# A change to a kernel

A Trainium2 kernel in raw Bass for eight cores. Each change is traced through the code before it is run; then its result is given, and at the end why.

## The inputs

From the reference program:

~~~python
kernel_name = 'mk_sandwich_d1_jaxref_2048_5f0d7f'
def setup_inputs(seed: int = 0):
    np.random.seed(seed)
    _w = jnp.asarray
    def _L0_attn_setup():
        import jax, jax.numpy as jnp
        import numpy as np
        import math
        D = 256
        N = 2048
        B = 8
        N_PLUS_1 = 2048
        key = jax.random.key(seed)
        k1, k2, k3, k4, k5 = jax.random.split(key, 5)
        scale = 1.0 / math.sqrt(D)
        return {'Z_in': jax.random.normal(k1, (B, D + 1, N), dtype=jnp.float32), 'A_l': jax.random.normal(k2, (D, D), dtype=jnp.float32) * scale, 'r_l': jax.random.normal(k3, (1,), dtype=jnp.float32), 'B_l': jax.random.normal(k4, (D, D), dtype=jnp.float32) * scale, 'C_l': jax.random.normal(k5, (D, D), dtype=jnp.float32) * scale}
    _L0_attn_in = _L0_attn_setup()
    def _L0_ffn_setup():
        import jax, jax.numpy as jnp
        import numpy as np
        HIDDEN = 2048
        INTER = 5632
        B, S = (2, 2048)
        def _ternary(key, shape):
            return jax.random.randint(key, shape, -1, 2).astype(jnp.float32)
        key = jax.random.key(seed)
        ks = jax.random.split(key, 7)
        x = jax.random.normal(ks[0], (B, S, HIDDEN), dtype=jnp.float32)
        gate_w = _ternary(ks[1], (INTER, HIDDEN))
        up_w = _ternary(ks[2], (INTER, HIDDEN))
        down_w = _ternary(ks[3], (HIDDEN, INTER))
        gate_s = jax.random.uniform(ks[4], (INTER,), minval=0.01, maxval=0.1, dtype=jnp.float32)
        up_s = jax.random.uniform(ks[5], (INTER,), minval=0.01, maxval=0.1, dtype=jnp.float32)
        down_s = jax.random.uniform(ks[6], (HIDDEN,), minval=0.01, maxval=0.1, dtype=jnp.float32)
        return {'x': x, 'gate_w': gate_w, 'up_w': up_w, 'down_w': down_w, 'gate_s': gate_s, 'up_s': up_s, 'down_s': down_s}
    _L0_ffn_in = _L0_ffn_setup()
    _d = {
        "L0_attn_Z_in": _L0_attn_in["Z_in"],
        "L0_attn_A_l": _L0_attn_in["A_l"],
        "L0_attn_r_l": _L0_attn_in["r_l"],
        "L0_attn_B_l": _L0_attn_in["B_l"],
        "L0_attn_C_l": _L0_attn_in["C_l"],
        "L0_ffn_gate_w": _L0_ffn_in["gate_w"],
        "L0_ffn_up_w": _L0_ffn_in["up_w"],
        "L0_ffn_down_w": _L0_ffn_in["down_w"],
        "L0_ffn_gate_s": _L0_ffn_in["gate_s"],
        "L0_ffn_up_s": _L0_ffn_in["up_s"],
        "L0_ffn_down_s": _L0_ffn_in["down_s"],
    }
    _x0 = _d["L0_attn_Z_in"]
    _d["L0_attn_Z_in"] = jax.random.normal(jax.random.fold_in(jax.random.key(seed), 1), (4, 2048, 2048), dtype=_x0.dtype)
    del _x0
    return _d
~~~

## The kernel

This version passes the check below. Parts that the changes do not touch are left out, as marked.

~~~python
from contextlib import ExitStack
import numpy as np
import ml_dtypes
import concourse.bass as bass
import concourse.mybir as mybir
from concourse.bass_utils import run_bass_kernel_spmd
F32 = mybir.dt.float32
BF16 = mybir.dt.bfloat16
AF = mybir.ActivationFunctionType
ALU = mybir.AluOpType
AX = mybir.AxisListType
P = 128
D = 2048
R = 1024
DT = R // P
NT = D // P
MQ = 512
NQ = D // MQ
J = 256
II = 5632
IT = II // P
HT = D // P
EPS = 1e-5
ORD = [2, 3, 0, 1, 4, 5, 6, 7]
BLKS = [6] * 6 + [8]
BASE = [sum(BLKS[:b]) for b in range(len(BLKS))]
NB = len(BLKS)
WS = 3
HS = 10
NM = IT
# ... lines 31 to 35 left out
PROD = {1: (A11, B11), 2: (A12, B21), 3: (S4, B22), 4: (A22, T4),
        5: (S1, T1), 6: (S2, T2), 7: (S3, T3)}
FULL, HEAD, REST = range(3)
COLS = (slice(0, MQ), slice(0, MQ - P), slice(MQ - P, MQ))
EARLY = 2
C_RL, C_MK, C_OM, C_LM, C_GS, C_US = 0, 1, 9, 17, 18, 62
C_N = 106
def build_nc():
    nc = bass.Bass("TRN2", target_bir_lowering=False,
                   dynamic_dma_scratch_size=4096)
    t_x = nc.dram_tensor("x", [R, D], F32, kind="ExternalInput")
    t_xf = nc.dram_tensor("xcol", [DT - 2, P, NT, P], F32, kind="ExternalInput")
    t_xtop = nc.dram_tensor("xtop", [J, D], F32, kind="ExternalInput")
    t_bc = nc.dram_tensor("bc", [P, 3, 2, J], F32, kind="ExternalInput")
    t_cpk = nc.dram_tensor("cpk", [P, C_N], F32, kind="ExternalInput")
    t_idm = nc.dram_tensor("idm", [P, 2, P], BF16, kind="ExternalInput")
    t_gu = nc.dram_tensor("gu", [NM, P, 4, R], F32, kind="ExternalInput")
    t_dw = nc.dram_tensor("dw", [2, IT, P, 2, MQ], F32, kind="ExternalInput")
    t_ds = nc.dram_tensor("dsr", [P, D], F32, kind="ExternalInput")
    t_y = nc.dram_tensor("y", [R, D], F32, kind="ExternalOutput")
    t_mu = nc.dram_tensor("mu", [DT - 2, P], F32, kind="Internal")
    t_c21 = nc.dram_tensor("c21", [4, P, R], F32, kind="Internal")
    es = ExitStack()
    glob = ExitStack()
    def sb(name, shape, dtype=F32, stack=glob):
        return stack.enter_context(nc.sbuf_tensor(name, shape, dtype))
# ... lines 62 to 100 left out
    def views(size, *groups):
        out = []
        for group in groups:
            with ExitStack() as s:
                out.append([sb(n, sh, dt, s) for n, sh, dt in group])
        sb(f"hold{nc.sbuf_base}", [P, size // 4])
        return out
    ((vp, lc, pc), (stg,), (hdn, tmp)) = views(
# ... lines 109 to 112 left out
        [("hdn", [P, HS, R], BF16), ("tmp", [P, 4, MQ], F32)])
    ((_, bcb, amixb, gT, Xn, V, mub, _, att),
     (bop, _, acch, stage, dT),
     (x1r, junk, _, accl), (_, dwm), (_, wx, tmpe, wse)) = views(
        122880,
        [("padA", [P, 32768 // 4], F32),
         ("bcb", [P, 2, 2, J], BF16), ("amixb", [P, 2, J], BF16),
         ("gT", [P, 2, J], BF16),
         ("Xn", [P, 2, D], BF16), ("V", [P, 2, D], BF16),
         ("mub", [P, 2, P], F32), ("padD", [P, 3072 // 4], F32), ("att", [P, NT, D], BF16)],
        [("bop", [P, 7, 8, MQ], BF16), ("padH", [P, 4, R], F32),
         ("acch", [P, 4, D], F32), ("stage", [P, 2, MQ], F32),
# ... lines 125 to 128 left out
        [("padK", [P, 73728 // 4], F32), ("wx", [P, 4, R], BF16),
         ("tmpe", [P, 7, MQ], F32), ("wse", [P, EARLY, R], BF16)])
    ((xf, xT, xr), (wr, ws, sg, dwr, dS), (_, dwl), (_, dsB)) = views(
        70656,
        [("xf", [P, 3, NT, P], F32), ("xT", [P, 3, NT, P], BF16),
         ("xr", [P, 4, D], F32)],
        [("wr", [P, WS, 4, R], BF16), ("ws", [P, 2, 2, R], BF16),
# ... lines 136 to 141 left out
    ps = psum.enter_context(nc.psum_tensor("ps", [P, 8, MQ], F32))
    GB = (6, 7)
    def t0_bank(k):
        return {5: 2, 6: 1}.get(k, k % 4)
    XT_D = (0, 1, 4, 5, 6, 7)
    def xc_by(i, nt=NT - 1):
        k = XT_D.index(i)
        return 4 * k + nt // 4 + 1
    def lt_by(i):
        return a_lt, 2 * i + 2
    def sem(name):
        return es.enter_context(nc.semaphore(name))
# ... lines 154 to 163 left out
    d_y = [sem(f"d_y{k}") for k in range(4)]
    d_xf = [sem(f"d_xf{s}") for s in range(3)]
    d_mo, d_mb = sem("d_mo"), sem("d_mb")
    p_lt, a_lt, v_xc = sem("p_lt"), sem("a_lt"), sem("v_xc")
    d_wx = sem("d_wx")
    p_g, p_v, p_s, p_xt, p_m = (sem(n) for n in (
        "p_g", "p_v", "p_s", "p_xt", "p_m"))
    p_p, p_d = sem("p_p"), sem("p_d")
    v_eps, v_idle, v_own, v_mv, v_g, v_nb, v_xn, v_v, v_att = (
# ... lines 173 to 189 left out
    ATT_A = [(0, 2, 3, 5, 7), (0, 2, 4, 6), (0, 2, 4, 6), (0, 2, 4, 6)]
    def att_by(n):
        on_a = sum(p in ATT_A[q] for q in range(4) for p in range(8)
                   if 8 * q + p <= n)
        if n % 8 in ATT_A[n // 8]:
            return a_att, on_a
        return v_att, n + 1 - on_a + (n == 31)
    def pair_bank(n):
        q, p = n // 8, n % 8
        return (4, 6, 0)[n % 3 if q < 2 else (p + 1) % 2]
    MIX = [(0, 0), (0, 1), (0, 2), (1, 0), (1, 1), (0, 3), (1, 2), (1, 3)]
    MIX += [(i, q) for i in range(2, DT) for q in range(NQ)]
    MIX_N = {t: k + 1 for k, t in enumerate(MIX)}
# ... lines 203 to 205 left out
    P_EARLY = [(2, 1, FULL), (2, 2, FULL), (0, 1, FULL), (1, 1, FULL),
# ... lines 207 to 210 left out
    P_N = {t: i + 1 for i, t in enumerate(P_EARLY)}
    def pn(m, k, c=FULL):
        if (m, k, c) in P_N:
            return P_N[m, k, c]
        n = len(P_EARLY)
        if k in (1, 2):
            return n + 7 * (m - 3) + {1: 4, 2: 6}[k]
        n += 7 * (m - 2)
        if m == NM - 1:
            return n + {6: 1, 5: 2, 7: 3, 4: 4, 3: 5}[k]
        return n + {6: 1, 5: 2, 7: 3, 4: 5, 3: 7}[k]
    C_EARLY = [(0, 1, FULL), (1, 1, FULL), (0, 6, HEAD), (1, 6, HEAD),
               (2, 1, FULL), (0, 7, HEAD), (1, 7, HEAD), (0, 6, REST),
               (1, 6, REST), (0, 7, REST), (1, 7, REST)]
    C_N_EARLY = {t: i + 1 for i, t in enumerate(C_EARLY)}
    def cn(m, k, c=FULL):
        if (m, k, c) in C_N_EARLY:
            return C_N_EARLY[m, k, c]
        return len(C_EARLY) + 3 * (m - 2) + {1: 0, 6: 1, 7: 2}[k]
    def tmp_of(m, k):
        if m < EARLY or (m, k) == (EARLY, 1):
            return tmpe[:, 3 * m + {1: 0, 6: 1, 7: 2}[k], :]
        return tmp[:, (3 * (m - 2) + {1: 0, 6: 1, 7: 2}[k] - 1) % 4, :]
    J_EARLY = [(0, 2, FULL), (1, 2, FULL), (0, 7, HEAD), (1, 7, HEAD),
               (0, 3, HEAD), (1, 3, HEAD), (0, 7, REST), (1, 7, REST),
               (0, 3, REST), (1, 3, REST), (2, 2, FULL)]
    J_N = {t: i + 1 for i, t in enumerate(J_EARLY)}
    def jn(m, k, c=FULL):
        if (m, k, c) in J_N:
            return J_N[m, k, c]
        n = len(J_EARLY)
        if k == 2:
            return n + 3 * (m - 3) + 2
        n += 3 * (m - 2)
        if m == NM - 1:
            return n + {7: 1, 3: 2}[k]
        return n + {7: 1, 3: 3}[k]
    H_EARLY = [(0, 0, FULL), (1, 1, HEAD), (1, 0, HEAD), (0, 1, HEAD),
               (1, 1, REST), (1, 0, REST), (0, 1, REST)]
    H_N = {t: i + 1 for i, t in enumerate(H_EARLY)}
    def hn(gi, h, c=REST):
        if gi < 2:
            return H_N[gi, h, FULL if (gi, h) == (0, 0) else c]
        return len(H_EARLY) + 4 * (gi // 2 - 1) + {
            (0, 0): 1, (1, 1): 2, (1, 0): 3, (0, 1): 4}[(gi % 2, h)]
    def wn(m, k):
        return 3 * m + k
    TS = (T1, T2, T3, T4)
    def tn(i, t):
        return 4 * (i - 4) + TS.index(t) + 1
    def banks_of(m):
        if m < EARLY:
            return m, 2 + m
        r = 2 * (m - 2)
        return (4, 6, 7)[r % 3], (4, 6, 7)[(r + 1) % 3]
    def bank_2(m):
        return (6, 7)[m] if m < EARLY else 5
    def w_by(m):
        if m == 3:
            return d_wx, 16
        return d_w[m % WS], 16 * (m // WS + (0 if m % WS == 0 and m > 3 else 1))
    def w_of(m):
        return wx[:, :, :] if m == 3 else wr[:, m % WS, :, :]
    LI_H = {2: (0, 0), 7: (1, 1), 4: (1, 0), 3: (0, 1)}
    LAST = DT - 1
    LB = NB - 1
    def blk_of(gi):
        return next(k for k in range(NB) if gi < BASE[k] + BLKS[k])
    def w_at(m, k):
        if k == S4 and m < EARLY:
            return wse[:, m, :]
        if k in (S1, S4):
            return ws[:, m % 2, 0, :]
        if k == S2:
            return ws[:, m % 2, 1, :]
        return w_of(m)[:, k, :]
    def dw_row(gi, hc):
        k = gi - BASE[LB]
        t = dwl[:, k] if k < 6 else dwm[:, k - 6]
        return t[:, hc % 2, hc // 2, :]
    def unit(m):
        b = blk_of(m)
        n = m - BASE[b]
        return None if b == 0 or n > 3 else 4 * (b - 1) + n
    STEPS = ((A11, B11), (A12, B21), (S2, T2), (S1, T1), (S3, T3), (S4, B22),
             (A22, T4))
    UNITS = 4 * LB
    STEP_V = {0: 1, 1: 2, 2: 3, 3: 4, 4: 5, 5: 6}
    def row(tt, lo=0, hi=D):
        if tt < 4:
            t = acch[:, tt, lo:hi]
        elif hi - lo == D:
            return accl[:, :, tt - 4, :]
        else:
            t = accl[:, lo // R, tt - 4, lo % R:lo % R + hi - lo]
        return halves(t) if hi - lo == D else t
    def halves(t):
        return t.rearrange("p (d c) -> p d c", d=2)
    def sync(e):
        def load_x(i):
            dt = ORD[i]
            e.dma_start(xr[:, i % 4, :],
                        t_x.ap()[dt * P:(dt + 1) * P, :]).then_inc(
                            d_xl[i % 4], 16)
        def store_x1(i):
            dt = ORD[i]
            e.wait_ge(v_x1, i + 1)
            e.dma_start(t_y.ap()[dt * P:(dt + 1) * P, :],
                        xr[:, i % 4, :]).then_inc(d_sp[i], 16)
        for k, (lo, hi) in enumerate([(0, R), (R, D)]):
            for jt in range(2):
                e.dma_start(xr[:, 2 + jt, lo:hi],
                            t_xtop.ap()[jt * P:(jt + 1) * P, lo:hi]).then_inc(
                                d_xt[jt][k], 16)
        e.wait_ge(d_xt[0][1], 16)
        load_x(0)
        e.dma_start(idm[:, :, :], t_idm.ap()).then_inc(d_idm, 16)
        e.dma_start(cpk[:, :], t_cpk.ap()).then_inc(d_cpk, 16)
        load_x(1)
        def load_xf(k):
            if k >= 3:
                e.wait_ge(v_xc, xc_by(XT_D[k - 3]))
            e.dma_start(xf[:, k % 3, :, :], t_xf.ap()[k]).then_inc(
                d_xf[k % 3], 16)
        def mean(i):
            k = XT_D.index(i)
            dt = ORD[i]
            e.wait_ge(v_nmu, i + 1)
            e.dma_start(t_mu.ap()[k].unsqueeze(1),
                        nmu1[:, dt:dt + 1]).then_inc(d_mo, 16)
            if k >= 2:
                e.wait_ge(v_xc, xc_by(XT_D[k - 2]))
            e.wait_ge(d_mo, 16 * (k + 1))
            e.dma_start(mub[:, k % 2, :],
                        t_mu.ap()[k].partition_broadcast(P)).then_inc(d_mb, 16)
        load_xf(0)
        e.dma_start(stg[:, 2, :, :], t_bc.ap()[:, 2]).then_inc(d_amx, 16)
        load_xf(1)
        mean(0)
        e.wait_ge(v_xn, 4)
        load_x(2)
        mean(1)
        e.wait_ge(a_xn, 4)
        load_x(3)
        load_xf(2)
        load_xf(3)
        load_xf(4)
        for p in range(DT):
            if 4 <= p + 2 < DT:
                mean(p + 2)
            if 4 <= p + 3 < DT:
                e.wait_ge(d_sp[p - 1], 16)
                e.wait_ge(a_lnf, p)
                load_x(p + 3)
            if p == 3:
                load_xf(5)
            store_x1(p)
        e.wait_ge(p_p, pn(NM - 3, 3))
        e.dma_start(dsB[:, :], t_ds.ap()).then_inc(d_ds, 16)
        e.wait_ge(p_p, pn(NM - 1, 3))
        e.wait_ge(d_sp[6], 16)
        e.dma_start(x1r[:, 0, :], t_y.ap()[6 * P:7 * P, :]).then_inc(d_xo6, 16)
        e.wait_ge(d_c, 16 * UNITS)
        e.dma_start(accl[:, 0, :, :],
                    t_c21.ap().rearrange("t p c -> p t c")).then_inc(d_cl, 16)
        e.wait_ge(d_sp[7], 16)
        e.dma_start(x1r[:, 1, :], t_y.ap()[7 * P:8 * P, :]).then_inc(d_xo7, 16)
        for k in range(2):
            e.wait_ge(v_st6, k + 1)
            e.dma_start(t_y.ap()[6 * P:7 * P, k * R:(k + 1) * R],
                        row(6, k * R, (k + 1) * R)).then_inc(d_y[k], 16)
        for k in range(4):
            ks = slice(k * MQ, (k + 1) * MQ)
            e.wait_ge(v_st7, k + 1)
            e.dma_start(t_y.ap()[7 * P:8 * P, ks],
                        row(7, k * MQ, (k + 1) * MQ)).then_inc(d_y[k], 16)
        e.wait_ge(d_ya, 96)
        for k in range(4):
            e.wait_ge(d_y[k], 32 if k < 2 else 16)
    def gpsimd(e):
        def load_w(m):
            e.dma_start(w_of(m), t_gu.ap()[m]).then_inc(w_by(m)[0], 16)
        def next_w(m):
            e.wait_ge(v_w4, m + 1)
            e.wait_ge(p_p, pn(m, 4, REST if m < EARLY else FULL))
            load_w(m + 3)
        def load_dw(b, j, p):
            gi = BASE[b] + 2 * p
            e.dma_start(
                dwr[:, j, 2 * p:2 * p + 2, :, :],
                t_dw.ap()[j, gi:gi + 2].rearrange(
                    "t p d c -> p t d c")).then_inc(d_dw[j], 16)
        def load_row(k):
            dst = dwl[:, k] if k < 6 else dwm[:, k - 6]
            e.dma_start(dst, t_dw.ap()[:, BASE[LB] + k].rearrange(
                "j p d c -> p j d c")).then_inc(d_dl[k // 6], 16)
        e.wait_ge(d_xt[0][0], 16)
        e.dma_start(bcb[:, :, :, :], t_bc.ap()[:, 0:2]).then_inc(d_bc, 16)
        for m in range(3):
            e.wait_ge(v_xc, xc_by(m + 5))
            load_w(m)
        e.wait_ge(p_m, MIX_N[(LAST, 3)])
        load_w(3)
        next_w(1)
        e.wait_ge(d_sp[5], 16)
        e.wait_ge(a_lnf, 6)
        load_dw(0, 0, 0)
        load_dw(0, 0, 1)
        for m in range(2, NM):
            b = blk_of(m)
            n = m - BASE[b]
            u = unit(m)
            if b:
                if n < 2:
                    if u == 0:
                        e.wait_ge(d_sp[6], 16)
                        e.wait_ge(a_lnf, 7)
                    if n == 0:
                        load_dw(b - 1, 1, 0)
                        load_dw(b - 1, 1, 1)
                    else:
                        load_dw(b - 1, 1, 2)
                elif b < LB and n < 4:
                    e.wait_ge(p_d, 7 * (4 * b - 2))
                    if n == 2:
                        load_dw(b, 0, 0)
                        load_dw(b, 0, 1)
                    else:
                        load_dw(b, 0, 2)
                elif b == LB and n < 7:
                    e.wait_ge(p_d, 7 * (4 * b - 2) if n < 4 else 28 * b)
                    for k in {2: (0,), 3: (1,), 4: (), 5: (2, 3, 4),
                              6: (5, 6, 7)}[n]:
                        load_row(k)
            if m + 3 < NM:
                next_w(m)
            if m == 2:
                load_dw(0, 0, 2)
            if u is not None:
                e.wait_ge(a_st, u + 1)
                dst = t_c21.ap()[2 * (n % 2):2 * (n % 2) + 2, :,
                                 (n // 2) * MQ:(n // 2 + 1) * MQ].rearrange(
                                     "t p c -> p t c")
                if b == 1:
                    e.dma_start(dst, stage[:, :, :]).then_inc(d_c, 16)
                else:
                    e.dma_start(dst, stage[:, :, :],
                                accum_op=ALU.add).then_inc(d_c, 16)
        for tt in range(6):
            e.wait_ge(a_nrm, tt + 1)
            e.wait_ge(d_sp[ORD.index(tt)], 16)
            e.dma_start(halves(t_y.ap()[tt * P:(tt + 1) * P, :]), row(tt),
                        accum_op=ALU.add).then_inc(d_ya, 16)
    def tensor(e):
        def idle(n):
            for _ in range(n):
                e.matmul(ps[:, 3, :], att[:, NT - 1, 0:P],
                         att[:, NT - 1, 0:MQ], start=True, stop=True)
        def v_mm(q, banks):
            if q == 0:
                e.wait_ge(v_g, 2)
                e.wait_ge(v_xn, 1)
                e.wait_ge(a_xn, 1)
            elif q == 1:
                e.wait_ge(v_xn, 4)
                e.wait_ge(a_xn, 4)
            else:
                e.wait_ge(a_v, q)
                e.wait_ge(v_v, q)
            for jt in range(2):
                for kt in range(2):
                    t = e.matmul(
                        ps[:, banks[jt], :], gT[:, kt, jt * P:(jt + 1) * P],
                        Xn[:, kt, q * MQ:(q + 1) * MQ],
                        start=(kt == 0), stop=(kt == 1))
                t.then_inc(p_v, 1)
        def score_mm(q, nt):
            n = 8 * q + nt // 2
            bk = pair_bank(n) + nt % 2
            if nt == 0:
                e.wait_ge(a_v, q + 1)
                e.wait_ge(v_v, q + 1)
            if q == 0 and nt % 4 == 0:
                e.wait_ge(v_xn, nt // 4 + 1)
                e.wait_ge(a_xn, nt // 4 + 1)
            if nt % 2 == 0:
# ... lines 497 to 506 left out
        def t0_mm(i, q, nt):
            k = MIX_N[(i, q)] - 1
            if nt == 0:
                if i not in XT_D:
                    e.wait_ge(a_xt, i - 1)
                    e.wait_ge(v_xt, i - 1)
# ... lines 513 to 519 left out
                else:
                    e.wait_ge(*att_by(14))
            if i in XT_D and q == 0 and nt % 4 == 0:
                e.wait_ge(v_xc, xc_by(i, nt))
            if i == 0 and nt % 2 == 0:
                e.wait_ge(*att_by(8 * q + nt // 2))
            t = e.matmul(
                ps[:, t0_bank(k), :], xT[:, i % 3, nt, :],
                att[:, nt, q * MQ:(q + 1) * MQ],
                start=(nt == 0), stop=(nt == NT - 1))
            if nt == NT - 1:
                t.then_inc(p_m, 1)
        def t0(i, q):
            for nt in range(NT):
                t0_mm(i, q, nt)
# ... lines 535 to 636 left out
        def down_step(u, k):
# ... lines 638 to 666 left out
            for z in range(2):
                lo = (2 * tp + z) * P
                for p in range(3):
                    even, odd = (BASE[b] + 2 * p) % HS, (BASE[b] + 2 * p + 1) % HS
# ... lines 671 to 674 left out
                    else:
                        lhs = dS[:, (S1, S2, S4).index(ka), p, :]
                    if kb in (B11, B12):
                        rhs = dwr[:, j, 2 * p, kb // B12, :]
                    elif kb in (B21, B22):
                        rhs = dwr[:, j, 2 * p + 1, kb // B22, :]
                    else:
                        rhs = dT[:, (T1, T2, T4).index(kb), p, :]
                    at = lo + (MQ if ka in (A21, A22) else 0)
                    t = e.matmul(
                        ps[:, 2 * (k % 2) + z, :], lhs[:, at:at + P], rhs,
# ... lines 686 to 688 left out
        def down_mm(tt, gi, hc, bk):
            return e.matmul(
                ps[:, bk, :], hdn[:, gi % HS, tt * P:(tt + 1) * P],
                dw_row(gi, hc),
                start=(gi == BASE[LB]), stop=(gi == IT - 1))
        def down_needs(gi, tt):
            e.wait_ge(v_h, hn(gi, tt // 4))
            if tt == 0 and gi == BASE[LB]:
                e.wait_ge(d_dl[0], 96)
            if tt == 0 and gi == IT - 2:
                e.wait_ge(d_dl[1], 32)
# ... lines 700 to 715 left out
        for nt in range(NT):
            score_mm(1, nt)
            if nt == 11:
                v_mm(2, (2, 3))
        def spread(i, q, lo, nt):
            if nt < lo:
                return
            at = -(-(nt - lo) * NT // (NT - lo))
            to = -(-(nt + 1 - lo) * NT // (NT - lo))
            for k in range(at, to):
                t0_mm(i, q, k)
# ... lines 727 to 802 left out
            for hc in range(4):
                t = down_mm(0, gi, hc, hc)
        t.then_inc(p_d, 1)
        for tt in range(1, DT):
            for hc in range(4):
                bk = 4 * (tt % 2) + hc
                if tt == 1:
                    e.wait_ge(*((v_j, jn(NM - 2, 3)), (v_j, jn(NM - 1, 2)),
                                (v_h, hn(IT - 1, 0)),
                                (v_j, jn(NM - 1, 3)))[hc])
                elif tt == 2:
                    e.wait_ge(v_a, 6 * UNITS + 1)
                else:
                    e.wait_ge(v_p, 2 * (tt - 3) + hc // 2 + 1)
                for gi in range(BASE[LB], IT):
                    if tt == 4 and hc == 0:
                        down_needs(gi, tt)
                    t = down_mm(tt, gi, hc, bk)
                t.then_inc(p_d, 1)
    def vector(e):
        own = [0]
        def mine(ins):
            own[0] += 1
            ins.then_inc(v_own, 1)
        def settle():
            e.wait_ge(v_own, own[0])
        def chunk(i, c):
            if c == 0:
                e.wait_ge(d_xl[i % 4], 16 * (i // 4 + 1))
                if i > 0:
                    e.wait_ge(v_nmu, i)
            e.bn_stats(bn6[:, c, :],
                       xr[:, i % 4, c * MQ:(c + 1) * MQ]).then_inc(v_st, 1)
        def ends(i):
            dt = ORD[i]
            e.wait_ge(v_st, 4 * i + 4)
            mine(e.bn_aggr(mv1[:, dt, :],
                           bn6[:, :, :].rearrange("p a b -> p (a b)")))
            settle()
            e.tensor_scalar_mul(nmu1[:, dt:dt + 1], mv1[:, dt, 0:1],
                                -1.0).then_inc(v_nmu, 1)
            mine(e.tensor_scalar(e1[:, dt:dt + 1], mv1[:, dt, 1:2], EPS, EPS,
                                 ALU.add, ALU.mult))
            rl = cpk[:, C_RL:C_RL + 1]
            if dt < 2:
                if i == 2:
                    e.wait_ge(d_cpk, 16)
                e.wait_ge(a_sd, i - 1)
                mine(e.tensor_tensor(
                    sS[:, dt:dt + 1], sd1[:, dt:dt + 1],
                    cpk[:, C_OM + dt:C_OM + dt + 1], ALU.mult))
                settle()
                e.scalar_tensor_tensor(
                    sS[:, dt:dt + 1], cpk[:, C_MK + dt:C_MK + dt + 1], rl,
                    sS[:, dt:dt + 1], ALU.mult, ALU.add).then_inc(v_ss, 1)
            else:
                if i == 0:
                    e.wait_ge(d_cpk, 16)
                e.tensor_tensor(
                    sS[:, dt:dt + 1], cpk[:, C_MK + dt:C_MK + dt + 1], rl,
                    ALU.mult).then_inc(v_ss, 1)
        def v_out(q, banks):
            e.wait_ge(p_v, 2 * q + 2)
            e.tensor_copy(V[:, 1, q * MQ:(q + 1) * MQ],
                          ps[:, banks[1], :]).then_inc(v_v, 1)
        def att_out(n):
            q, p = n // 8, n % 8
            if p in ATT_A[q]:
                return
            bk = pair_bank(n)
            e.wait_ge(p_s, n + 1)
            e.tensor_scalar_max(
                att[:, 2 * p:2 * p + 2, q * MQ:(q + 1) * MQ],
                ps[:, bk:bk + 2, :], 0.0).then_inc(v_att, 1)
            if n == 31:
                e.wait_ge(v_att, att_by(n)[1] - 1)
                e.tensor_scalar(att[:, NT - 1, D - 1:D], att[:, NT - 1, D - 1:D],
                                cpk[:, C_LM:C_LM + 1], None,
                                ALU.mult).then_inc(v_att, 1)
        def xt_out(i):
            e.wait_ge(p_xt, 2 * i - 2)
            src = ps[:, 6:8, :].rearrange("p b c -> p (b c)")
            e.tensor_copy(xT[:, i % 3, 8:16, :],
                          src.rearrange("p (k c) -> p k c", c=P)).then_inc(
                              v_xt, 1)
        def center(i, quarters=(0, 1, 2, 3)):
            k = XT_D.index(i)
            e.wait_ge(d_mb, 16 * (k + 1))
            e.wait_ge(d_xf[k % 3], 16 * (k // 3 + 1))
            if i >= 3:
                e.wait_ge(p_m, MIX_N[(i - 3, 3)])
            lo, n = 4 * quarters[0], len(quarters)
            e.tensor_tensor(
                xT[:, i % 3, lo:lo + 4 * n, :],
                xf[:, k % 3, lo:lo + 4 * n, :],
                mub[:, k % 2, :].unsqueeze(1).broadcast_to([P, 4 * n, P]),
                ALU.add).then_inc(v_xc, n)
        def epi(i, q):
            dt, k = ORD[i], MIX_N[(i, q)]
            qs = slice(q * MQ, (q + 1) * MQ)
            e.wait_ge(p_m, k)
            if q == 0:
                e.wait_ge(v_ss, i + 1)
                if i == 0:
                    e.wait_ge(a_amx, 1)
                if i > 1:
                    e.wait_ge(v_x1, i - 1)
            e.scalar_tensor_tensor(
                vp[:, i % 2, qs], ps[:, t0_bank(k - 1), :], sS[:, dt:dt + 1],
                xr[:, i % 4, qs], ALU.mult, ALU.add,
                accum_out=nacc[:, dt, q:q + 1]).then_inc(v_epi, 1)
        def norm_a_sum(i):
            dt = ORD[i]
            c = slice(dt, dt + 1)
            e.wait_ge(v_epi, MIX_N[(i, 3)])
            mine(e.reduce_sum(m1s[:, c], nacc[:, dt, :], AX.X))
            settle()
            mine(e.scalar_tensor_tensor(
                va[:, c], m1s[:, c], -1.0 / (D * D), m1s[:, c],
                ALU.mult, ALU.mult))
        def norm_a_var(i):
            dt = ORD[i]
            c = slice(dt, dt + 1)
            e.wait_ge(a_sq1, SQ1_N[(i, 1)])
            mine(e.reduce_sum(q1s[:, c], sq1[:, dt, :], AX.X))
            settle()
            e.scalar_tensor_tensor(
                va[:, c], q1s[:, c], 1.0 / D, va[:, c],
                ALU.mult, ALU.add).then_inc(v_va, 1)
        def x1(i):
            dt = ORD[i]
            c = slice(dt, dt + 1)
            e.wait_ge(a_rn, i + 1)
            e.scalar_tensor_tensor(
                xr[:, i % 4, :], vp[:, i % 2, :], rN[:, c], xr[:, i % 4, :],
                ALU.mult, ALU.add, accum_out=s2a[:, c]).then_inc(v_x1, 1)
        def norm_b_var(i):
            dt = ORD[i]
            c = slice(dt, dt + 1)
            e.wait_ge(v_x1, i + 1)
            mine(e.scalar_tensor_tensor(
                vb[:, c], s2a[:, c], -1.0 / (D * D), s2a[:, c],
                ALU.mult, ALU.mult))
            mine(e.scalar_tensor_tensor(
                cN[:, c], m1s[:, c], -1.0 / D, rN[:, c], ALU.mult, ALU.mult))
            e.wait_ge(v_own, own[0] - 1)
            e.wait_ge(a_sq2, i + 1)
            e.scalar_tensor_tensor(
                vb[:, c], q2a[:, c], 1.0 / D, vb[:, c],
                ALU.mult, ALU.add).then_inc(v_vb, 1)
        def norm_b_bias(i):
            dt = ORD[i]
            c = slice(dt, dt + 1)
            e.wait_ge(a_r2, i + 1)
            e.scalar_tensor_tensor(
                ng2[:, c], s2a[:, c], -1.0 / D, r2[:, c],
                ALU.mult, ALU.mult).then_inc(v_ng, 1)
        def t_sum(i, t):
            o = (ORD[i] % 4) * P
            in0, in1 = {T1: (B12, B11), T2: (B22, T1), T3: (B22, B12),
                        T4: (B21, T2)}[t]
            if t == T1:
                e.wait_ge(*lt_by(i))
            elif t == T2:
                e.wait_ge(v_ts, tn(i, T1))
            elif t == T4:
                e.wait_ge(v_ts, tn(i, T2))
            e.tensor_tensor(
                bop[:, t, :, o:o + P], bop[:, in0, :, o:o + P],
                bop[:, in1, :, o:o + P], ALU.subtract).then_inc(v_ts, 1)
        def gated(gi, h, q, src, cols=FULL):
            if gi < HS:
                e.wait_ge(v_x1, min(7 + gi // 4, 8))
            else:
                e.wait_ge(p_d, 28 * (blk_of(gi - HS) + 1))
            e.wait_ge(a_s, hn(gi, h, cols))
            at = COLS[cols]
            e.scalar_tensor_tensor(
                hdn[:, gi % HS, h * MQ + at.start:h * MQ + at.stop], src,
                cpk[:, C_US + gi:C_US + gi + 1], sg[:, q, at],
                ALU.mult, ALU.mult).then_inc(v_h, 1)
        def w_sum(m, k):
            out, in0, in1, op = (
                (S1, A21, A22, ALU.add), (S2, S1, A11, ALU.subtract),
                (S3, A11, A21, ALU.subtract), (S4, A12, S2, ALU.subtract))[k]
            if k == 0:
# ... lines 989 to 1001 left out
        def join(m, k, cols=FULL):
            a_bk, b_bk = banks_of(m)
            at = COLS[cols]
            src = {2: 1, 7: 7, 3: 6}[k]
            bk = bank_2(m) if k == 2 else b_bk
            e.wait_ge(p_p, pn(m, 5 if k == 7 else k, cols))
            e.wait_ge(a_c, cn(m, src, cols))
            e.tensor_tensor(tmp_of(m, src)[:, at], tmp_of(m, src)[:, at],
                            ps[:, bk, at], ALU.add).then_inc(v_j, 1)
        def gated_join(m, k, cols=FULL):
            if m % 2:
                li, h = LI_H[k]
                at = COLS[cols]
                e.wait_ge(v_j, jn(m, k, cols))
                gated(2 * (m // 2) + li, h, 2 * li + h,
                      tmp_of(m, {2: 1, 7: 7, 3: 6}[k])[:, at], cols)
        def gated_last(m, cols=FULL):
            e.wait_ge(p_p, pn(m, 4, cols))
            gated(2 * (m // 2) + 1, 0, 2,
                  ps[:, banks_of(m)[0], COLS[cols]], cols)
# ... lines 1022 to 1036 left out
                (b12, b22, b12), (dT[:, 2, :, :], b21, dT[:, 1, :, :]))[k]
            e.tensor_tensor(out, in0, in1, ALU.subtract).then_inc(v_dt, 1)
        def hd_sums(b, p):
            even, odd = (BASE[b] + 2 * p) % HS, (BASE[b] + 2 * p + 1) % HS
            a11, a21 = hdn[:, even, 0:MQ], hdn[:, even, MQ:R]
            a12, a22 = hdn[:, odd, 0:MQ], hdn[:, odd, MQ:R]
            if p == 0:
                if b == 0:
                    e.wait_ge(d_sp[7], 16)
                    e.wait_ge(a_lnf, 8)
                else:
                    e.wait_ge(p_d, 28 * b)
            e.wait_ge(v_h, hn(BASE[b] + 2 * p + 1, 1))
            e.wait_ge(v_h, hn(BASE[b] + 2 * p, 1))
            n = 4 * (3 * b + p)
            e.tensor_tensor(dS[:, 0, p, :], a21, a22, ALU.add).then_inc(v_ds, 1)
            e.wait_ge(v_ds, n + 1)
            e.tensor_tensor(dS[:, 1, p, :], dS[:, 0, p, :], a11,
                            ALU.subtract).then_inc(v_ds, 1)
            e.wait_ge(v_ds, n + 2)
            e.tensor_tensor(dS[:, 2, p, :], a12, dS[:, 1, p, :],
                            ALU.subtract).then_inc(v_ds, 1)
            e.tensor_tensor(a21, a11, a21, ALU.subtract).then_inc(v_ds, 1)
        def down_out(u, k):
            b, j, tp = u // 4, u % 4 // 2, u % 2
            o = j * MQ
            two = slice(2 * tp, 2 * tp + 2)
            dst = (acch[:, two, o:o + MQ], acch[:, two, R + o:R + o + MQ],
                   acc22[:, two, o:o + MQ])[(Q11, Q11, Q12, Q22, Q22, Q12)[k]]
            src = ps[:, 2 * (k % 2):2 * (k % 2) + 2, :]
            e.wait_ge(p_d, 7 * u + k + 1)
            if b == 0 and k in (0, 2, 3):
                e.tensor_copy(dst, src).then_inc(v_a, 1)
            else:
                if k == 0:
                    e.wait_ge(v_a, 6 * u)
                elif k in (1, 4, 5):
                    e.wait_ge(v_a, 6 * u + {1: 1, 4: 4, 5: 3}[k])
                e.tensor_tensor(dst, dst, src, ALU.add).then_inc(v_a, 1)
        e.memset(eps_c[:, :], EPS).then_inc(v_eps, 1)
        e.memset(att[:, NT - 1, 0:MQ], 0.0).then_inc(v_idle, 1)
        for k in range(2):
            for jt in range(2):
                e.wait_ge(d_xt[jt][k], 16)
                for c in (2 * k, 2 * k + 1):
                    mine(e.bn_stats(bnx[:, jt, c, :],
                                    xr[:, 2 + jt, c * MQ:(c + 1) * MQ]))
        settle()
        for jt in range(2):
            e.bn_aggr(mvx[:, jt, :],
                      bnx[:, jt, :, :].rearrange("p a b -> p (a b)")).then_inc(
                          v_mv, 1)
        for kt in range(2):
            e.wait_ge(p_g, kt + 1)
            e.tensor_copy(gT[:, kt, :], ps[:, GB[kt], 0:J]).then_inc(v_g, 1)
        e.wait_ge(a_rx, 1)
        e.wait_ge(v_mv, 2)
        e.scalar_tensor_tensor(nbx[:, :], mvx[:, 1, 0:1], -1.0, rx[:, 1:2],
                               ALU.mult, ALU.mult).then_inc(v_nb, 1)
        for q in range(NQ):
            qs = slice(q * MQ, (q + 1) * MQ)
            e.tensor_scalar(Xn[:, 0, qs], xr[:, 2, qs], mvx[:, 0, 0:1],
                            rx[:, 0:1], ALU.subtract, ALU.mult).then_inc(
                                v_xn, 1)
        v_out(0, (0, 1))
        chunk(0, 0)
        chunk(0, 1)
        for p in range(8):
            att_out(p)
            if p == 1:
                chunk(0, 2)
            elif p == 3:
                chunk(0, 3)
            elif p == 5:
                v_out(1, (2, 3))
            elif p == 6:
                ends(0)
        for p in range(8):
            att_out(8 + p)
            if p < 4:
                chunk(1, p)
            elif p == 4:
                ends(1)
            elif p == 5:
                v_out(2, (2, 3))
            elif p == 6:
                center(0, (0,))
            else:
                center(0, (1,))
        for p in range(8):
            att_out(16 + p)
            if p == 0:
                center(0, (2,))
                center(0, (3,))
            elif p < 4:
                center(1, (p - 1,))
            elif p == 4:
                v_out(3, (2, 3))
                center(1, (3,))
            elif p == 5:
                chunk(2, 0)
            elif p == 6:
                chunk(2, 1)
        for p in range(8):
            att_out(24 + p)
            if p == 0:
                epi(0, 0)
            elif p == 1:
                chunk(2, 2)
            elif p == 2:
                epi(0, 1)
            elif p == 3:
                chunk(2, 3)
                ends(2)
            elif p == 4:
                chunk(3, 0)
            elif p == 5:
                chunk(3, 1)
            elif p == 6:
                chunk(3, 2)
            else:
                chunk(3, 3)
                ends(3)
        epi(0, 2)
        xt_out(2)
        epi(1, 0)
        epi(1, 1)
        epi(0, 3)
        norm_a_sum(0)
        norm_a_var(0)
        x1(0)
        epi(1, 2)
        norm_b_var(0)
        norm_b_bias(0)
        epi(1, 3)
        for i in range(2, DT):
            p = i - 1
            ahead = i + 2 < DT
            norm_a_sum(p)
            norm_a_var(p)
            x1(p)
            epi(i, 0)
            if ahead and i > 2:
                chunk(i + 2, 0)
            epi(i, 1)
            if i == 2:
                xt_out(3)
            if 4 <= i + 1 < DT:
                center(i + 1)
            if 4 <= i - 2:
                for t in TS:
                    t_sum(i - 2, t)
            if ahead and i > 2:
                chunk(i + 2, 1)
            norm_b_var(p)
            norm_b_bias(p)
            epi(i, 2)
            if ahead:
                for c in range(2 if i > 2 else 0, 4):
                    chunk(i + 2, c)
                ends(i + 2)
            epi(i, 3)
        norm_a_sum(LAST)
        for k in range(3):
            w_sum(0, k)
        norm_a_var(LAST)
        x1(LAST)
        for t in (T1, T2, T3):
            t_sum(6, t)
        norm_b_var(LAST)
        w_sum(1, 0)
        norm_b_bias(LAST)
        w_sum(1, 1)
        t_sum(6, T4)
        w_sum(1, 2)
        join(0, 2)
        w_sum(0, 3)
        w_sum(1, 3)
        join(1, 2)
        gated_join(1, 2)
        join(0, 7, HEAD)
        t_sum(LAST, T1)
        t_sum(LAST, T2)
        join(1, 7, HEAD)
        gated_join(1, 7, HEAD)
        t_sum(LAST, T3)
        t_sum(LAST, T4)
        join(0, 3, HEAD)
        gated_last(1, HEAD)
        join(1, 3, HEAD)
        gated_join(1, 3, HEAD)
        w_sum(2, 0)
        w_sum(2, 1)
        join(0, 7, REST)
        join(1, 7, REST)
        join(0, 3, REST)
        join(1, 3, REST)
        gated_join(1, 7, REST)
        gated_last(1, REST)
        gated_join(1, 3, REST)
        join(2, 2)
        w_sum(2, 2)
        for m in range(2, NM):
            b, u = blk_of(m), unit(m)
            n = m - BASE[b]
            more = m + 1 < NM
            if n == 0:
                hd_sums(b - 1, 2)
            if more:
                w_sum(m + 1, 0)
            if u is not None:
                down_out(u, 0)
            if more:
                w_sum(m + 1, 1)
            if u is not None:
                down_out(u, 1)
            if n == 2 and b:
                dw_sums(b - 1, 1, 3)
            join(m, 7)
            gated_join(m, 7)
            w_sum(m, 3)
            if b < LB and n == 5:
                hd_sums(b, 0)
            if u is not None:
                down_out(u, 2)
                down_out(u, 3)
            if more:
                if m % 2:
                    gated_last(m)
                w_sum(m + 1, 2)
                if u is not None:
                    down_out(u, 4)
                join(m + 1, 2)
                gated_join(m + 1, 2)
# ... lines 1271 to 1284 left out
        gated_join(NM - 1, 3)
        def add(tt, lo, hi):
            at = row(tt, lo, hi).rearrange("p (a b) -> p a b", b=MQ)
            e.wait_ge(p_d, 7 * UNITS + 1 + 4 * (tt - 1) + hi // MQ)
            bk = 4 * (tt % 2)
            e.tensor_tensor(at, at, ps[:, bk + lo // MQ:bk + hi // MQ, :],
                            ALU.add).then_inc(v_p, 1)
        def scale(tt, lo, hi):
            at = row(tt, lo, hi)
            n = hi // R if tt < LAST else hi // MQ
            k = n - 1
            e.wait_ge(v_p, 2 * (tt - 1) + n)
            e.scalar_tensor_tensor(
                at, at, 1.0, dsB[:, lo:hi], ALU.mult,
                ALU.mult, accum_out=wpart[:, tt % 2, k:k + 1]).then_inc(v_sc, 1)
        def means(tt):
            c = slice(tt, tt + 1)
            mine(e.tensor_scalar_mul(nmW[:, c], wsum[:, c], -1.0 / D))
            mine(e.scalar_tensor_tensor(
                vw[:, c], wsum[:, c], -1.0 / (D * D), wsum[:, c],
                ALU.mult, ALU.mult))
        def joined(tt):
            n = 4 if tt == LAST else 2
            e.wait_ge(v_sc, 1 + 2 * (tt - 1) + n)
            mine(e.reduce_sum(wsum[:, tt:tt + 1], wpart[:, tt % 2, 0:n], AX.X))
            settle()
            means(tt)
        def variance(tt):
            c = slice(tt, tt + 1)
            settle()
            e.scalar_tensor_tensor(
                vw[:, c], wsq[:, c], 1.0 / D, vw[:, c],
                ALU.mult, ALU.add).then_inc(v_vw, 1)
        def bias(tt):
            c = slice(tt, tt + 1)
            e.wait_ge(a_rw, tt + 1)
            e.scalar_tensor_tensor(
                bW[:, c], nmW[:, c], rW[:, c], cN[:, c],
                ALU.mult, ALU.add).then_inc(v_bw, 1)
        def sum_x1(tt, lo, hi):
            return e.tensor_tensor(
                row(tt, lo, hi), row(tt, lo, hi), x1r[:, tt - 6, lo:hi],
                ALU.add)
        first = acch[:, 0, :].rearrange("p (a b) -> p a b", b=MQ)
        e.wait_ge(p_d, 7 * UNITS + 1)
        e.wait_ge(v_a, 6 * UNITS)
        e.tensor_tensor(first, first, ps[:, 0:4, :], ALU.add).then_inc(v_a, 1)
        e.wait_ge(d_ds, 16)
        e.wait_ge(v_a, 6 * UNITS + 1)
# ... lines 1334 to 1338 left out
        for tt in range(1, LAST):
            if tt == 4:
                e.wait_ge(d_cl, 16)
            add(tt, 0, R)
            scale(tt, 0, R)
            e.wait_ge(a_sqw, tt)
            variance(tt - 1)
            add(tt, R, D)
            bias(tt - 1)
            scale(tt, R, D)
            joined(tt)
        for k in range(2):
            add(LAST, k * MQ, (k + 1) * MQ)
            scale(LAST, k * MQ, (k + 1) * MQ)
        e.wait_ge(a_sqw, 7)
        variance(6)
        add(LAST, R, R + MQ)
        scale(LAST, R, R + MQ)
        bias(6)
        add(LAST, R + MQ, D)
        scale(LAST, R + MQ, D)
        joined(LAST)
# ... lines 1361 to 1374 left out
    def scalar(e):
        own = [0]
        def mine(ins):
            own[0] += 1
            ins.then_inc(a_own, 1)
        def settle():
            e.wait_ge(a_own, own[0])
        def v_out(q, banks):
            e.wait_ge(p_v, 2 * q + 1)
            e.copy(V[:, 0, q * MQ:(q + 1) * MQ],
                   ps[:, banks[0], :]).then_inc(a_v, 1)
        def att_out(n):
            q, p = n // 8, n % 8
            if p not in ATT_A[q]:
                return
            bk = pair_bank(n)
            e.wait_ge(p_s, n + 1)
            e.activation(att[:, 2 * p:2 * p + 2, q * MQ:(q + 1) * MQ],
                         ps[:, bk:bk + 2, :], AF.Relu).then_inc(a_att, 1)
        def cast(i, half):
            dt = ORD[i]
            hs = slice(half * R, (half + 1) * R)
            if half == 0:
                e.wait_ge(v_nmu, i + 1)
                if i == 3:
                    e.wait_ge(p_xt, 2)
            e.activation(pc[:, hs], xr[:, i % 4, hs], AF.Identity,
                         bias=nmu1[:, dt:dt + 1]).then_inc(a_cast, 1)
        def sd(i):
            c = slice(ORD[i], ORD[i] + 1)
            e.wait_ge(v_nmu, i + 1)
            mine(e.activation(lnt1[:, c], mv1[:, ORD[i], 1:2], AF.Ln,
                              bias=eps_c[:, :]))
            settle()
            e.activation(sd1[:, c], lnt1[:, c], AF.Exp,
                         scale=0.5).then_inc(a_sd, 1)
        def xt_out(i):
            e.wait_ge(p_xt, 2 * i - 3)
            src = ps[:, 4:6, :].rearrange("p b c -> p (b c)")
            e.copy(xT[:, i % 3, 0:8, :],
                   src.rearrange("p (k c) -> p k c", c=P)).then_inc(a_xt, 1)
        def lt_out(i, g):
            b = 2 if (i, g) == (6, 0) else 6 if i == LAST else 4 + 2 * g
            dt = ORD[i]
            o = (dt % 4) * P
            c = 2 * (dt // 4) + g
            e.wait_ge(p_lt, 2 * i + g + 1)
            e.copy(bop[:, c, :, o:o + P],
                   ps[:, b:b + 2, :].rearrange(
                       "p b (k c) -> p (b k) c", c=P)).then_inc(a_lt, 1)
        def square1(i, half):
            dt = ORD[i]
            hs = slice(half * R, (half + 1) * R)
            e.wait_ge(v_epi, MIX_N[(i, 2 * half + 1)])
            if i >= 2:
                e.wait_ge(p_lt, 2 * i - 2)
            e.activation(lc[:, i % 2, hs], vp[:, i % 2, hs], AF.Square,
                         accum_out=sq1[:, dt, half:half + 1]).then_inc(
                             a_sq1, 1)
        def norm_a(i):
            c = slice(ORD[i], ORD[i] + 1)
            e.wait_ge(v_va, i + 1)
            mine(e.activation(lnA[:, c], va[:, c], AF.Ln, bias=e1[:, c]))
            settle()
            e.activation(rN[:, c], lnA[:, c], AF.Exp,
                         scale=-0.5).then_inc(a_rn, 1)
        def square2(i):
            c = slice(ORD[i], ORD[i] + 1)
            e.wait_ge(v_x1, i + 1)
            e.wait_ge(a_sq1, SQ1_N[(i, 1)])
            e.activation(lc[:, i % 2, :], xr[:, i % 4, :], AF.Square,
                         accum_out=q2a[:, c]).then_inc(a_sq2, 1)
        def norm_b(i):
            c = slice(ORD[i], ORD[i] + 1)
            e.wait_ge(v_vb, i + 1)
            mine(e.activation(lnB[:, c], vb[:, c], AF.Ln, bias=eps_c[:, :]))
            settle()
            e.activation(r2[:, c], lnB[:, c], AF.Exp,
                         scale=-0.5).then_inc(a_r2, 1)
            e.wait_ge(v_ng, i + 1)
            e.activation(lc[:, i % 2, :], xr[:, i % 4, :], AF.Identity,
                         scale=r2[:, c], bias=ng2[:, c]).then_inc(a_lnf, 1)
        def silu(gi, h, q, src, cols=FULL):
            if gi >= 2:
                e.wait_ge(v_h, hn(gi - 2, h))
            e.activation(sg[:, q, COLS[cols]], src, AF.Silu,
                         scale=cpk[:, C_GS + gi:C_GS + gi + 1]).then_inc(a_s, 1)
        def take(m, k, cols=FULL):
            at = COLS[cols]
            e.wait_ge(p_p, pn(m, k, cols))
            if cn(m, k) > len(C_EARLY) + 4:
                n = 3 * (m - 2) + {1: 0, 6: 1, 7: 2}[k] - 4
                m0, k0 = 2 + n // 3, (2, 3, 7)[n % 3]
                li, h = LI_H[k0]
                gi = 2 * (m0 // 2) + li
                e.wait_ge(v_h if m0 % 2 else a_s, hn(gi, h))
            e.copy(tmp_of(m, k)[:, at],
                   ps[:, banks_of(m)[0], at]).then_inc(a_c, 1)
        def joined(m, k, cols=FULL):
            if m % 2 == 0:
                li, h = LI_H[k]
                e.wait_ge(v_j, jn(m, k, cols))
                silu(2 * (m // 2) + li, h, 2 * li + h,
                     tmp_of(m, {2: 1, 7: 7, 3: 6}[k])[:, COLS[cols]], cols)
        def silu_last(m, cols=FULL):
            e.wait_ge(p_p, pn(m, 4, cols))
            silu(2 * (m // 2) + 1, 0, 2,
                 ps[:, banks_of(m)[0], COLS[cols]], cols)
# ... lines 1483 to 1587 left out
        def squares(tt, k):
            ks = slice(0, D) if k is None else slice(k * MQ, (k + 1) * MQ)
            s = wsq[:, tt:tt + 1] if k is None else qpart[:, tt % 2, k:k + 1]
            e.wait_ge(v_sc, 1 + 2 * tt if k is None else 2 * tt + k)
            if tt:
                e.wait_ge(a_sqw, tt + (k or 0))
            e.activation(halves(junk[:, :]) if k is None else junk[:, ks],
                         row(tt, ks.start, ks.stop), AF.Square,
                         accum_out=s).then_inc(a_sqw, 1)
        def rstd(tt):
            c = slice(tt, tt + 1)
            e.wait_ge(v_vw, tt + 1)
            mine(e.activation(lnW[:, c], vw[:, c], AF.Ln, bias=eps_c[:, :]))
            settle()
            e.activation(rW[:, c], lnW[:, c], AF.Exp,
                         scale=-0.5).then_inc(a_rw, 1)
        def normed(tt, k):
            c = slice(tt, tt + 1)
            ks = slice(0, D) if k is None else slice(k * MQ, (k + 1) * MQ)
            e.wait_ge(v_bw, tt + 1)
            e.activation(row(tt, ks.start, ks.stop),
                         row(tt, ks.start, ks.stop), AF.Identity,
                         scale=rW[:, c], bias=bW[:, c]).then_inc(a_nrm, 1)
# ... lines 1611 to 1615 left out
        def normed_half(k):
            c = slice(6, 7)
            at = row(6, k * R, (k + 1) * R)
            e.wait_ge(v_bw, 7)
            e.activation(at, at, AF.Identity, scale=rW[:, c],
                         bias=bW[:, c]).then_inc(a_nrm, 1)
# ... lines 1622 to 1641 left out
def kernel(L0_attn_Z_in, L0_attn_A_l, L0_attn_r_l, L0_attn_B_l, L0_attn_C_l,
# ... lines 1643 to 1645 left out
    Z = np.asarray(L0_attn_Z_in, dtype=f32)
# ... lines 1647 to 1656 left out
    def pack_w(w):
        return w.T.reshape(HT, P, IT, P).transpose(2, 1, 0, 3).reshape(
            IT, P, D)
    def two(m):
        return m.reshape(2, P, J).transpose(1, 0, 2)
# ... lines 1662 to 1665 left out
    dw = np.ascontiguousarray(
        down_w.T.reshape(IT, P, 2, 2, MQ).transpose(3, 0, 1, 2, 4))
    ds = np.ascontiguousarray(np.broadcast_to(down_s.reshape(1, D), (P, D)))
    eye = np.eye(P, dtype=f32)
    nc = build_nc()
# ... lines 1671 to 1704 left out
~~~

## The check

Each version is built for the chip and then run in the instruction-level simulator with its race detector on. The run must end, and the outputs must be finite and agree with the reference within bounds. A version can fail by a data race, a semaphore race, a deadlock, NaN or inf, wrong values, a read of memory that it has not written, or a refusal by the build. The simulator fills memory that was never written with NaN and refuses most reads of bytes that still belong to an earlier tile.

## Change 1, to the kernel above

~~~diff
--- before.py
+++ after.py
@@ -388,6 +388,18 @@
         for k in range(4):
             e.wait_ge(d_y[k], 32 if k < 2 else 16)
     def gpsimd(e):
+        def center(i, quarters=(0, 1, 2, 3)):
+            k = XT_D.index(i)
+            e.wait_ge(d_mb, 16 * (k + 1))
+            e.wait_ge(d_xf[k % 3], 16 * (k // 3 + 1))
+            if i >= 3:
+                e.wait_ge(p_m, MIX_N[(i - 3, 3)])
+            lo, n = 4 * quarters[0], len(quarters)
+            e.tensor_tensor(
+                xT[:, i % 3, lo:lo + 4 * n, :],
+                xf[:, k % 3, lo:lo + 4 * n, :],
+                mub[:, k % 2, :].unsqueeze(1).broadcast_to([P, 4 * n, P]),
+                ALU.add).then_inc(v_xc, n)
         def load_w(m):
             e.dma_start(w_of(m), t_gu.ap()[m]).then_inc(w_by(m)[0], 16)
         def next_w(m):
@@ -406,9 +418,11 @@
                 "j p d c -> p j d c")).then_inc(d_dl[k // 6], 16)
         e.wait_ge(d_xt[0][0], 16)
         e.dma_start(bcb[:, :, :, :], t_bc.ap()[:, 0:2]).then_inc(d_bc, 16)
-        for m in range(3):
-            e.wait_ge(v_xc, xc_by(m + 5))
-            load_w(m)
+        for i in XT_D:
+            center(i)
+            if i >= 5:
+                e.wait_ge(v_xc, xc_by(i))
+                load_w(i - 5)
         e.wait_ge(p_m, MIX_N[(LAST, 3)])
         load_w(3)
         next_w(1)
@@ -885,18 +899,6 @@
             e.tensor_copy(xT[:, i % 3, 8:16, :],
                           src.rearrange("p (k c) -> p k c", c=P)).then_inc(
                               v_xt, 1)
-        def center(i, quarters=(0, 1, 2, 3)):
-            k = XT_D.index(i)
-            e.wait_ge(d_mb, 16 * (k + 1))
-            e.wait_ge(d_xf[k % 3], 16 * (k // 3 + 1))
-            if i >= 3:
-                e.wait_ge(p_m, MIX_N[(i - 3, 3)])
-            lo, n = 4 * quarters[0], len(quarters)
-            e.tensor_tensor(
-                xT[:, i % 3, lo:lo + 4 * n, :],
-                xf[:, k % 3, lo:lo + 4 * n, :],
-                mub[:, k % 2, :].unsqueeze(1).broadcast_to([P, 4 * n, P]),
-                ALU.add).then_inc(v_xc, n)
         def epi(i, q):
             dt, k = ORD[i], MIX_N[(i, q)]
             qs = slice(q * MQ, (q + 1) * MQ)
@@ -1119,20 +1121,10 @@
                 ends(1)
             elif p == 5:
                 v_out(2, (2, 3))
-            elif p == 6:
-                center(0, (0,))
-            else:
-                center(0, (1,))
         for p in range(8):
             att_out(16 + p)
-            if p == 0:
-                center(0, (2,))
-                center(0, (3,))
-            elif p < 4:
-                center(1, (p - 1,))
-            elif p == 4:
+            if p == 4:
                 v_out(3, (2, 3))
-                center(1, (3,))
             elif p == 5:
                 chunk(2, 0)
             elif p == 6:
@@ -1181,8 +1173,6 @@
             epi(i, 1)
             if i == 2:
                 xt_out(3)
-            if 4 <= i + 1 < DT:
-                center(i + 1)
             if 4 <= i - 2:
                 for t in TS:
                     t_sum(i - 2, t)
~~~

### Trace

1. The diff, hunk by hunk.
 - `gpsimd` gains `center`: reads `xf[:, k % 3]` and `mub[:, k % 2]`, writes `xT[:, i % 3]`, waits on `d_mb`, `d_xf`, `p_m`, increments `v_xc`.
 - The three-trip `load_w` loop becomes a loop over `XT_D`, calling `center(i)` and, from i = 5, waiting on `v_xc` and calling `load_w(i - 5)`.
 - `vector` loses the definition of `center`.
 - Second attention loop: `center(0, (0,))` and `(1,)` go. Third loop: the rest of i = 0 and i = 1 go.
 - Main loop: `center(i + 1)` goes.

2. Names and operands. Every vector call of `center` in the printed text sits in a removed line, and the branches that stay still parse. The new instruction is a two-input add from SBUF F32 operands to a BF16 SBUF tile of 128 partitions. No PSUM operand appears. The Trainium skill (GPSIMD Engine Reference) has `tensor_tensor` among that engine's operations on its native partitions, with a slower rate only. Output `xT[:, i % 3, 0:16, :]` is [128, 16, 128], and so are `xf` and the broadcast `mub`. Legal.

3. Values of `v_xc`. Order is i = 0, 1, 4, 5, 6, 7 with k = 0 to 5, n = 4 each: 4, 8, 12, 16, 20, 24. `xc_by(5)` = 4*3+3+1 = 16, `xc_by(6)` = 20, `xc_by(7)` = 24. PE waits for i = 0 ask for 1 to 4, and for i = 1 for 5 to 8; a jump of 4 satisfies them after the whole tile is written. All increments come from one engine, so no second producer can satisfy a wait.

4. Can the waits close a cycle?
 - `center(0)` needs `d_mb` 16 and `d_xf[0]` 16. Sync issues `load_xf(0)`, then `mean(0)` after `v_nmu` 1, from `ends(0)` in vector's first attention loop. Vector needs nothing from `v_xc` there.
 - `center(1)` needs `d_mb` 32, from `mean(1)` after `v_nmu` 2 (`ends(1)`). `load_xf(3)` and `load_xf(4)` wait for 4 and 8, which these two supply.
 - `center(4)` waits `p_m` for (1, 3), 8 by `MIX`, plus `d_mb` 48. `mean(4)` comes at p = 2 after stores of x1(0) and x1(1), and waits for `v_xc` 4. None depend on i = 4.
 - `center(7)`, last, waits for (4, 3), `d_mb` 96 and `d_xf[2]` 32. `mean(7)` is at p = 5, after `store_x1(4)`, and waits `xc_by(5)` = 16. `load_xf(5)` at p = 3 waits `xc_by(4)` = 12. Both come earlier on the Pool queue.
 - The queue holds `load_w(0)` and `load_w(1)` before `center(6)` and `center(7)`, each waiting only for a centre already issued. No cycle.

5. Reuse of `xT`. Slots: i = 0, 3, 6 in 0; 1, 4, 7 in 1; 2, 5 in 2. `center(4)` waits for the readers of i = 1, `center(5)` of i = 2, `center(6)` of i = 3, `center(7)` of i = 4. The writes of slot 0 by both `xt_out(3)` reach `p_m` (3, 3), since `t0_mm` waits `a_xt` and `v_xt` for i not in `XT_D`. In the other direction, was `xt_out(3)` on vector ordered behind `center(0)` only by sharing the engine? It follows `epi(0, 3)`, whose `p_m` wait comes after PE waited on `v_xc` for i = 0. That orders write after write. Scalar's `xt_out(3)` waits on `p_xt` from the PE; the PE lines of `xt_tr` are left out, but centre 0 was already a different engine's write there, so the handoff through PE is unchanged in kind.

6. `xf` against `wr`. `xf` is 3*16*128*4 = 24576 bytes, `wr` 3*4*1024*2 = 24576, slot for slot 8192. `load_w(0)` replaces xf slot 0, last read by `center(5)` (k = 3), and waits 16; `load_w(1)` slot 1 after 20; `load_w(2)` slot 2 after 24. Since a semaphore is waited on, program order among Q7 cores is not relied upon. `ws` starts at 24576, over xT slots 0 and 1. The first `w_sum` follows `epi(7, 3)`, with `p_m` for the last tile, so centres 6 and 7 and all their readers are done. Closed.

7. `mub` against `bop`. Offsets: padA 32768, bcb 2048, amixb 1024, gT 1024, Xn 8192, V 8192 give `mub` at 53248 to 54272. `bop` is 7*8*512*2 = 57344 bytes, so its index 6 covers 49152 to 57344 and lies over `mub`. Row 4 of index 6 starts at 53248, exactly: `mub` slot 0 takes its bytes 0 to 511, slot 1 takes 512 to 1023. A `t_sum` writing index 6 could overwrite a mean that a centre still reads. Before, `center(7)` stood ahead of `t_sum(4)` on vector; that order is gone. Is there now a race?

8. By hand: `t_sum(4)` has o = (4 % 4)*128 = 0, bytes 0 to 255 of each row, so it touches `mub` slot 0. Slot 0's last reader is k = 4, `center(6)`. On vector, `t_sum(4)` is in trip i = 6 after `epi(6, 1)`, which waits for a matmul group that needed `v_xc` 20 at q = 0. So `center(6)` is complete. `center(7)` reads slot 1, and the DMA of `mean(7)` writes slot 1: bytes 512 to 1023, disjoint. `t_sum(5)` (bytes 256 to 511) comes after `epi(7, 1)`, thus after `v_xc` 24. `t_sum(6)` and `t_sum(7)`, which reach slot 1, come after `epi(7, 3)`. Every real overlap is ordered; only a detector that widens strided ranges would object. The `lt_out` writes go to indices 0 to 3, below 32768.

9. `mub` refill. `mean` for k >= 2 waits `xc_by(XT_D[k - 2])`, the completed reader of the slot, wherever it runs. `d_mb` increments of consecutive means come from the same sync queue as before; `center(0)` may now be waiting on 16 before `mean(1)` is issued, and that only makes the first wait tighter. Whether two means can be in flight rests on the waits in `mean`, whose lines the move leaves unaltered.

10. Vector's neighbours. `chunk`, `ends`, `v_out` and `epi` each carry their own waits, and none reads `xT`, `xf` or `mub`. The removed `p_m` waits had covered at most (4, 3); `epi` waits cover the same groups in vector order before `vp` or banks are touched. Sharing the port pair with GPSIMD costs time only. The add is the same F32 sum rounded to BF16, so values stand.

11. Weighing. No certain fault was found. The riskiest new access is `center(7)` on GPSIMD reading `mub` slot 1 while vector may be at `t_sum(4)`; the offset `o` keeps the bytes apart, and for later sums `e.wait_ge(p_m, k)` in `epi(7, q)` orders them. The forecast is a pass, with a small residue for the strided overlap and the left-out lines.

Verdict before the run: it passes the check (chance of passing: 87 in 100).

### Result

The version passed the check. It also gave the right result on a Trainium2 chip.

## Why change 1 passed

A near version failed with a data race:

~~~text
RaceCondition: Single-core race (core 0)
WRITE(wr) without proper synchronization with prior op READ(xf) which is Pool instruction #9, but this WRITE is only synchronized with Pool instructions through #7. The current op is SDMA packets on SWDGE queue 0 (qPoolDynamic) engines 0,1,2,3,4,5,6,7,8,9,10,11,12,13,14,15 (#1 on engine 0).
Prior Instruction I-168 :  PL TensorTensor out=[dt.bfloat16@xT_set+4096:[[6144, 128], [1, 2048]]] in=[dt.float32@xf_set:[[6144, 128], [1, 2048]], dt.float32@mub_set+128:[[256, 128], [0, 16], [1, 128]]] op=AluOpType.add  update:S[v_xc]+=4
[cut]
~~~

From that version to this one:

~~~diff
--- before.py
+++ after.py
@@ -422,4 +422,5 @@
             center(i)
             if i >= 5:
+                e.wait_ge(v_xc, xc_by(i))
                 load_w(i - 5)
         e.wait_ge(p_m, MIX_N[(LAST, 3)])
~~~

The easiest place to break is `load_w(i - 5)`, now directly behind `center(i)` on the same Pool queue. `wr` lies over `xf`: each `wr` slot is 4*1024*2 = 8192 bytes and each `xf` slot 16*128*4 = 8192. `load_w(0)` rewrites slot 0, which `center(5)` (k = 3) still reads.

Issue order does not order them. The Trainium skill (GPSIMD Engine Reference) states that a Pool instruction's completion gates only what waits on its semaphore and does not hold back the next Pool instruction. The message applies this to a DMA issued from Pool.

The line that holds it is `e.wait_ge(v_xc, xc_by(i))`: 16, 20 and 24 before loads 0, 1 and 2. Each value needs the completed read of the slot about to be overwritten.

The near version lacks exactly that line. Its message names the pair. The TensorTensor reads `xf_set` at offset 0 and `mub_set+128` and writes `xT_set+4096`, which is `center(5)`; the write to `wr` is a DMA on `qPoolDynamic`, synchronized only through Pool #7 while the reader is #9.

In the kernel before the change the centres ran on vector, and `e.wait_ge(v_xc, xc_by(m + 5))` stood before each load.

The trace in hindsight. Step 6 decided it: it paired `load_w(0)` with `center(5)`, recounted the waits 16, 20 and 24, and refused to rely on Pool program order. The near run confirms that this wait carries the case.

Steps 7 and 8 recount correctly: `mub` at 53248 to 54272 is row 4 of `bop` index 6, and with byte offsets 0, 256, 512 and 768 only `t_sum(4)` is kept off the live mean of `center(7)` by its place; the `p_m` waits in `epi` order the sums that do overlap a mean's bytes. The pass settles the doubt about a detector that widens strided ranges.

Step 5 rested partly on left-out `xt_tr` lines. Step 9 is thin: the wait in `center(0)` stays 16 in both versions, and `mean(1)` does not wait for `d_mb`. The simulator pass does not show that this shared count is safe on a chip; the one chip run gave the right result.

To carry over, when compute moves onto the Pool queue that also issues DMAs, check that each DMA overwriting bytes this compute reads is issued behind a wait that covers the compute's completion, or an explicit drain, since standing behind it on the queue does not order them.
